# A change to a kernel

A Trainium2 kernel in raw Bass. Each change is traced through the code before it is run; then its result is given, and at the end why.

## The inputs

The reference program's inputs, by name, type and shape:

~~~text
x: float32 [4, 2048, 512]
ctx_1024: float32 [4, 77, 512]
mask_Bx1x1xS2_ik0: int32 [4, 1, 1, 77]
g_xattn: float32 [1]
g_ffn: float32 [1]
L0_xattn_Wq: float32 [512, 512]
L0_xattn_Wk: float32 [512, 512]
L0_xattn_Wv: float32 [512, 512]
L0_xattn_Wo: float32 [512, 512]
L0_ffn_w_gate: float32 [2048, 512]
L0_ffn_w_up: float32 [2048, 512]
L0_ffn_w_down: float32 [512, 2048]
~~~

## The kernel

This version passes the check below. Parts that the changes do not touch are left out, as marked.

~~~python
import concourse.bass as bass
from concourse import mybir
from contextlib import ExitStack
B, S, DM = 4, 2048, 512
NK = 77
NH, DH = 16, 32
FF = 2048
P = 128
GT = 512
TT = GT // P
NG = B * S // GT
GPB = S // GT
KC = DM // P
HC = P // DH
SROWS = HC * NK
PJ = 3
PR = -(-SROWS // PJ)
SW = (PJ - 1) * PR + P
VC = P + HC
FN = FF // GT
FK = FF // P
MAGIC = 1.5 * 2.0 ** 23
EPS = 1e-5
QSHIFT = 2.0 ** -9
TOP = 2.0 ** 14
TENSOR_ORDER = """
    A:q00 F:xq00 A:q10 F:xq10 F:gu00 A:q20 F:gu01 A:q30 F:gu02 A:s00 A:s01 F:gu03 F:xq20 A:s10 A:s11 F:xq30 F:gu10
    A:s20 A:s21 F:gu11 A:s30 A:s31 F:gu12 F:gu13 A:mT00 F:hT00 A:sc00 A:sc01 F:down00 A:sc02 F:gu20 A:sc10 A:pv00
    A:sc11 A:pv01 F:gu21 A:sc12 A:aT00 F:gu22 A:sc20 A:pv10 A:sc21 A:pv11 F:gu23 A:sc22 A:aT10 F:hT10 F:down10
    A:sc30 A:pv20 A:sc31 A:pv21 F:gu30 A:sc32 A:aT20 F:gu31 A:pv30 F:gu32 A:pv31 N:xT00 F:gu33 N:xT10 A:aT30 F:hT20
    N:xT20 F:down20 N:xT30 A:wo00 F:hT30 A:wo10 F:down30 A:wo20 A:wo30
"""
SCALAR_ORDER = """
    A:q00 F:xq00 A:q10 F:xq10 F:gu00 A:q20 F:gu01 A:q30 F:gu02 F:gu03 F:xq20 F:xq30 F:gu10 F:hq00 F:gu11 F:gu12
    F:gu13 F:hT00 F:hq10 A:sc00 A:sc01 A:sc02 F:gu20 A:sc10 A:sc11 F:gu21 A:sc12 A:aT00 F:gu22 A:sc20 A:sc21 F:gu23
    A:sc22 A:aT10 F:hT10 F:hq20 A:sc30 A:sc31 F:gu30 A:sc32 A:aT20 F:gu31 F:gu32 N:xT00 F:gu33 N:xT10 A:aT30 F:hT20
    F:hq30 N:xT20 N:xT30 F:hT30 A:zq00 A:zq10 A:zq20 A:zq30
"""
VECTOR_ORDER = """
    A:q00 A:q10 F:gu00 F:hm00 A:q20 F:gu01 F:hm01 A:q30 F:gu02 F:hm02 A:s00 A:s01 F:gu03 F:hm03 F:hs00 A:s10 A:s11
    F:gu10 F:hm10 A:s20 A:s21 F:gu11 F:hm11 A:s30 A:s31 F:gu12 F:hm12 A:mh00 F:gu13 F:hm13 F:hs10 A:mT00 A:sc00
    A:sc01 F:down00 A:sc02 F:gu20 F:hm20 A:sc10 A:pv00 A:sc11 A:pv01 F:gu21 F:hm21 A:sc12 A:aT00 F:gu22 F:hm22
    A:sc20 A:pv10 A:sc21 A:pv11 F:gu23 F:hm23 F:hs20 A:sc22 A:aT10 F:down10 A:sc30 A:pv20 A:sc31 A:pv21 N:ln00
    F:gu30 F:hm30 A:sc32 A:aT20 F:gu31 F:hm31 N:xn00 A:pv30 F:gu32 F:hm32 A:pv31 N:xT00 N:xn10 F:gu33 F:hm33 F:hs30
    N:xT10 N:xn20 A:aT30 N:xT20 N:xn30 F:down20 N:xT30 A:wo00 A:st00 A:zn00 A:za00 A:wo10 A:st10 F:down30 A:wo20
    A:st20 A:zn10 A:za10 A:wo30 A:st30 A:zn20 A:za20 A:zn30 A:za30
"""
TENSOR_FIRST = """
    A:q00 A:q10 A:q20 A:q30 A:s00 A:s01 A:s10 A:s11 A:s20 A:s21 A:s30 A:s31 A:mT00 A:sc00 A:sc01 A:sc02 A:sc10
    A:pv00 A:sc11 A:pv01 A:sc12 A:aT00 A:sc20 A:pv10 A:sc21 A:pv11 A:sc22 A:aT10 A:sc30 A:pv20 A:sc31 A:pv21 A:sc32
    A:aT20 A:pv30 A:pv31 N:xT00 N:xT10 A:aT30 N:xT20 N:xT30 A:wo00 A:wo10 A:wo20 A:wo30
"""
SCALAR_FIRST = """
    A:q00 A:q10 A:q20 A:q30 W:ws00 W:ws01 W:ws02 W:ws03 W:wr00 W:wr01 W:wr02 W:wr03 W:wt00 W:wt01 W:wt02 W:wt03
    A:sc00 A:sc01 A:sc02 A:sc10 A:sc11 A:sc12 A:aT00 A:sc20 A:sc21 A:sc22 A:aT10 A:sc30 A:sc31 A:sc32 A:aT20 N:xT00
    N:xT10 A:aT30 N:xT20 N:xT30 W:ws10 W:ws11 W:ws12 W:ws13 W:wr10 W:wr11 W:wr12 W:wr13 W:wt10 W:wt11 W:wt12 W:wt13
# ... lines 57 to 67 stand in the diff
def gated_cross_attention_and_ternary_ffn(nc, x, ctx4, mask_keys, mask_cols, mask_rows, gates, wqT, wkT, wvT, woT,
                                          wgT, wuT, wdT, ident_c, sel_c, tmask_c, bmask_c, out):
    f32, f16, bf16 = mybir.dt.float32, mybir.dt.float16, mybir.dt.bfloat16
    f8, i32, i16 = mybir.dt.float8e4, mybir.dt.int32, mybir.dt.int16
    ALU, ACT, AX = mybir.AluOpType, mybir.ActivationFunctionType, mybir.AxisListType
    RADD, RMAX = bass.bass_isa.ReduceOp.add, bass.bass_isa.ReduceOp.max
    x_v = x.rearrange("b s d -> (b s) d").rearrange("(g t p) d -> g p t d", t=TT, p=P)
    out_v = out.rearrange("b s d -> (b s) d").rearrange("(g t p) d -> g p t d", t=TT, p=P)
    ctx = ExitStack()
    with ctx:
        def sb(name, shape, dt):
            return ctx.enter_context(nc.sbuf_tensor(name, shape, dt))
        def sem(name):
            return ctx.enter_context(nc.semaphore(name))
        wq_hi, wq_lo = sb("wq_hi", [P, KC, DM], f16), sb("wq_lo", [P, KC, DM], f16)
        wo_hi, wo_lo = sb("wo_hi", [P, KC, DM], f16), sb("wo_lo", [P, KC, DM], f16)
        k_hi, k_lo = sb("k_hi", [P, B, KC, SW], f16), sb("k_lo", [P, B, KC, SW], f16)
        v_hi = sb("v_hi", [PR, B, KC, PJ, VC], f16)
        v_lo = sb("v_lo", [PR, B, KC, PJ, P], f16)
        tern = [sb(n, [P, 4 * FF], f8) for n in ("tern_gate", "tern_up", "tern_down")]
# ... lines 88 to 91 left out
        con = sb("con", [P, 40], f32)
        xbig = sb("xbig", [P, 3 * TT * DM], f32)
        xs = xbig[:, 0:2 * TT * DM].rearrange("p (u t d) -> p u t d", u=2, t=TT)
# ... lines 95 to 102 left out
        work = sb("work", [P, 5120], f32)
        p32 = work[:, 0:PJ * GT].rearrange("p (j n) -> p j n", j=PJ)
        p_hi = work[:, 1536:3072].bitcast(f16).rearrange("p (u j n) -> p u j n", u=2, j=PJ)
        p_lo = work[:, 3072:4608].bitcast(f16).rearrange("p (u j n) -> p u j n", u=2, j=PJ)
# ... lines 107 to 113 left out
        region = sb("region", [P, 4 * FF], f32)
        h = region[:, 0:2 * FF].rearrange("p (u n) -> p u n", u=2)
        hT = region[:, 2 * FF:3 * FF].bitcast(bf16).rearrange("p (u k n) -> p u k n", u=2, k=FK)
        o2 = sb("o2", [P, 2, DM], f32)
        xqT = region[:, 3 * FF:3 * FF + 1024].bitcast(bf16).rearrange("p (k n) -> p k n", k=KC)
        z = region[:, 3 * FF + 1024:].rearrange("p (u d) -> p u d", u=2)
        st1, mv1, rs1 = sb("st1", [P, TT, 6], f32), sb("mv1", [P, TT, 2], f32), sb("rs1", [P, 4, TT], f32)
        st2, mv2, rs2 = sb("st2", [P, TT, 6], f32), sb("mv2", [P, TT, 2], f32), sb("rs2", [P, TT, 4], f32)
        pace = sb("pace", [P, 1], f32)
        rcp = sb("rcp", [P, 2, 2, HC], f32)
        fs = sb("fs", [P, TT, 16], f32)
        AMAX, AQ, SQ, AQ2, CG, KAP, HMX, HCL, HAQ, HRC, HSC, HOUT = range(12)
        hmx = sb("hmx", [P, 2, FN], f32)
# ... lines 127 to 134 stand in the diff
        k_mm, v_mm, v_masked, v_split, v_blocks = (sem(n) for n in ("k_mm", "v_mm", "v_masked", "v_split", "v_blocks"))
# ... lines 136 to 141 stand in the diff
        ln1_stats, ln1_rstd, xn_ready, xT_mm, xT_hi_ready, xT_lo_ready = (
            sem(n) for n in ("ln1_stats", "ln1_rstd", "xn_ready", "xT_mm", "xT_hi_ready", "xT_lo_ready"))
        q_mm, q_hi_ready, q_lo_ready, s_mm, smax_ready, mhl_ready, mT_mm, mT_ready = (
            sem(n) for n in ("q_mm", "q_hi_ready", "q_lo_ready", "s_mm", "smax_ready", "mhl_ready", "mT_mm", "mT_ready"))
        st_mm, exp_ready, p_hi_ready, p_lo_ready, pv_mm, sum_rcp, norm_ready = (
            sem(n) for n in ("st_mm", "exp_ready", "p_hi_ready", "p_lo_ready", "pv_mm", "sum_rcp", "norm_ready"))
        aT_mm, aT_hi_ready, aT_lo_ready, wo_mm, x2_ready = (
            sem(n) for n in ("aT_mm", "aT_hi_ready", "aT_lo_ready", "wo_mm", "x2_ready"))
        ln2_stats, ln2_rstd, ln2_amax, ln2_scale, ffn_scalars, z_ready, z_norm, xqT_mm, xqT_ready = (
            sem(n) for n in ("ln2_stats", "ln2_rstd", "ln2_amax", "ln2_scale", "ffn_scalars", "z_ready", "z_norm",
                             "xqT_mm", "xqT_ready"))
        gate_mm, up_mm, z_scale, tanh_ready, silu_ready, hmul_ready, hmax_ready, hscale_ready, hq_ready, hT_mm, hT_ready = (
            sem(n) for n in ("gate_mm", "up_mm", "z_scale", "tanh_ready", "silu_ready", "hmul_ready", "hmax_ready", "hscale_ready",
                             "hq_ready", "hT_mm", "hT_ready"))
        down_mm, out_ready = sem("down_mm"), sem("out_ready")
        (GX, GF, WQM, WOM, KM, VM, S_WQ, S_WO, S_K, S_V, I_WQ, I_WO, I_K, I_V, ESC, YSC, M_G, M_U, M_D, R_G, R_U, R_D,
         CG0, KAP0, OUT0, ACC) = range(26)
        def c(i, n=1, rows=P):
            return con[0:rows, i:i + n]
        wk32, wv32, wq32, wo32 = (region[:, i * FF:(i + 1) * FF].rearrange("p (k n) -> p k n", k=KC) for i in range(4))
        ctx32 = work[:, 0:KC * B * NK].rearrange("p (k b n) -> p k b n", k=KC, b=B)
        kt32 = q32[:, 0:KC * B * NK].rearrange("p (c b n) -> p c b n", c=KC, b=B)
        v32 = aT[0:NK, :].rearrange("p (b n) -> p b n", b=B)
        vhi_t = work[0:NK, 0:1024].bitcast(f16).rearrange("p (b n) -> p b n", b=B)
        vlo_t = work[0:NK, 1024:2048].bitcast(f16).rearrange("p (b n) -> p b n", b=B)
        vhi_p = work[0:PR, 2048:5120].bitcast(f16).rearrange("p (j b n) -> p j b n", j=PJ, b=B)
        vlo_p = xbig[0:PR, 3072:6144].bitcast(f16).rearrange("p (j b n) -> p j b n", j=PJ, b=B)
# ... lines 169 to 178 left out
        bmask = sb("bmask", [PR, PJ, VC], f32)
        segments = []
        r = 0
        while r < SROWS:
            n = min(NK - r % NK, PR - r % PR)
            segments.append((r // PR, r % PR, r % NK, n))
            r += n
        ln1_sums, rstd_step, dve_loop, dve_quant, dve_ffn, ln2_halves, hout_ready = (
            sem(n) for n in ("ln1_sums", "rstd_step", "dve_loop", "dve_quant", "dve_ffn", "ln2_halves", "hout_ready"))
# ... lines 188 to 196 left out
        def _(sp):
            sp.dma_start(wk32, wkT.rearrange("(k p) n -> p k n", p=P)).then_inc(wk_in, 16)
            sp.dma_start(ctx32, ctx4.rearrange("(k p) b n -> p k b n", p=P)).then_inc(ctx_in, 16)
            for dst, src in ((ident[:, :], ident_c), (tmask[:, :], tmask_c), (bmask[:, :, :], bmask_c),
                             (mi_cols, mask_cols), (mi_keys, mask_keys), (mi_rows, mask_rows), (c(GX, 2), gates), (sel32, sel_c)):
                sp.dma_start(dst, src).then_inc(consts_in, 16)
            sp.dma_start(wv32, wvT.rearrange("(k p) n -> p k n", p=P)).then_inc(wv_in, 16)
            sp.dma_start(wq32, wqT.rearrange("(k p) n -> p k n", p=P)).then_inc(wq_in, 16)
            sp.dma_start(wo32, woT.rearrange("(k p) n -> p k n", p=P)).then_inc(wq_in, 16)
            for u in range(2):
                sp.sem_inc(out_free[u], 16)
# ... lines 208 to 236 stand in the diff
                    sp.dma_start(out_v[bass.ds(g, 1), :, t, :].rearrange("g p d -> (g p) d"), o2[:, t % 2, :]).then_inc(out_free[t % 2], 16)
            with sp.Fori(0, NG - 2) as g:
                sp.wait_ge(x2_ready, g * TT + TT)
                sp.wait_ge(x_in, g * 16 + 32)
                sp.dma_start(xs[:, bass.ds(g % 2, 1), :, :].rearrange("p u t d -> p (u t) d"),
                             x_v[bass.ds(g + 2, 1)].rearrange("g p t d -> (g p) t d")).then_inc(x_in, 16)
                store(g)
            with sp.Fori(NG - 2, NG) as g:
                store(g)
            for u in range(2):
                sp.wait_ge(out_free[u], 16 + 16 * NG * TT // 2)
        @block.gpsimd
        def _(pool):
            n_step = [0]
            def link(ins):
                n_step[0] += 1
                ins.then_inc(pool_step, 1)
                pool.wait_ge(pool_step, n_step[0])
            for b_ in (k_hi, k_lo):
                nc.gpsimd.memset(b_[:, :, :, :], 0.0).then_inc(cast_ready, 1)
            for i, value in enumerate((EPS, -0.5, 1.5)):
                nc.gpsimd.memset(lnc[:, i, :], value).then_inc(cast_ready, 1)
            pool.wait_ge(wmax_ready, 2)
            nc.gpsimd.partition_all_reduce(c(WQM, 2), c(WQM, 2), P, RMAX).then_inc(wmax_all, 1)
            pool.wait_ge(kmax_ready, 1)
            nc.gpsimd.partition_all_reduce(c(KM), c(KM), P, RMAX).then_inc(kmax_all, 1)
            def newton(ve, y, t1, t2, var, steps, last):
# ... lines 264 to 267 left out
                eps, neg_half, three_halves = (lnc[:, i, 0:n] for i in range(3))
                step(nc.gpsimd.tensor_tensor(ve, var, eps, ALU.add), 1)
                step(nc.gpsimd.tensor_tensor(y, ve, neg_half, ALU.pow), 2)
                step(nc.gpsimd.tensor_tensor(t1, y, y, ALU.mult), 3)
                step(nc.gpsimd.tensor_tensor(t2, t1, ve, ALU.mult), 4)
# ... lines 273 to 278 stand in the diff
            def ln2(g, before):
                for t in range(TT):
                    done = before + 7 * t
                    pool.wait_ge(ln2_stats, g * TT + (t + 1))
                    newton(*(rs2[:, t, i:i + 1] for i in range(4)), mv2[:, t, 1:2], done, ln2_rstd)
                    aq, cg, kap, sq = (fs[:, t, i:i + 1] for i in (AQ, CG, KAP, AQ2))
                    pool.wait_ge(ln2_scale, g * TT + (t + 1))
                    nc.gpsimd.tensor_tensor(cg, aq, c(CG0), ALU.mult).then_inc(ffn_scalars, 1)
# ... lines 287 to 306 stand in the diff
                ln2(g, g * RS + 12)
            ln2(NG - 1, (NG - 1) * RS + 6)
        @block.scalar
        def _(act):
            n_step = [0]
            def link(ins):
                n_step[0] += 1
                ins.then_inc(act_step, 1)
                act.wait_ge(act_step, n_step[0])
            act.wait_ge(consts_in, 16 * 8)
            link(nc.scalar.activation(c(GX, 2), c(GX, 2), ACT.Tanh))
            nc.scalar.activation(ident16[:, :], ident[:, :], ACT.Copy).then_inc(gate_tanh, 1)
            nc.scalar.activation(sel[:, :, :], sel32, ACT.Copy).then_inc(gate_tanh, 1)
            act.wait_ge(w_scaled, 1)
            nc.scalar.activation(wq_hi[:, :, :], wq32, ACT.Copy, scale=c(S_WQ)).then_inc(w_hi_ready, 1)
            nc.scalar.activation(wo_hi[:, :, :], wo32, ACT.Copy, scale=c(S_WO)).then_inc(w_hi_ready, 1)
            act.wait_ge(cast_ready, 2 + 3)
            act.wait_ge(k_scaled, 1)
            for hh in range(HC):
                rows = slice(hh * DH, (hh + 1) * DH)
# ... lines 327 to 333 stand in the diff
                act.wait_ge(wmean_ready, i + 1)
                nc.scalar.activation(region[:, j * FF:(j + 1) * FF], region[:, j * FF:(j + 1) * FF], ACT.Copy, bias=MAGIC,
                                     scale=c(R_G + i)).then_inc(wround_ready, 1)
            def weight_ternary(_, i, j):
                act.wait_ge(wclip_ready, 4 * i + j + 1)
                nc.scalar.activation(tern[i][:, j * FF:(j + 1) * FF], region[:, j * FF:(j + 1) * FF], ACT.Copy, bias=-MAGIC,
                                     saturate=False).then_inc(tern_ready, 1)
            def xT(g, t, _):
                act.wait_ge(xT_mm, g * TT + (t + 1))
                nc.scalar.activation(xT_hi[:, :, t * P:(t + 1) * P], pb[XBANK[t]][:, :].rearrange("p (c n) -> p c n", c=KC),
                                     ACT.Copy).then_inc(xT_hi_ready, 1)
            def q(g, cc, _):
                act.wait_ge(q_mm, g * KC + (cc + 1))
                nc.scalar.activation(q_hi[:, cc, :], pb[4 + cc][:, :], ACT.Copy, scale=QSHIFT).then_inc(q_hi_ready, 1)
            def sc(g, cc, j):
                k = g * (KC * PJ) + (cc * PJ + j + 1)
                act.wait_ge(st_mm, k)
                if cc:
# ... lines 352 to 358 stand in the diff
                nc.scalar.activation(p_hi[0:PR, cc % 2, j, :], pb[5 + j][0:PR, :], ACT.Exp, scale=c(ESC, rows=PR)).then_inc(p_hi_ready, 1)
            def a_high(g, cc, _):
                act.wait_ge(aT_mm, g * KC + (cc + 1))
                nc.scalar.activation(aT_hi[:, cc, :], pb[4][:, :], ACT.Copy).then_inc(aT_hi_ready, 1)
            def z_quant(g, t, _):
                act.wait_ge(z_scale, g * TT + (t + 1))
                nc.scalar.activation(z[:, t % 2, :], z[:, t % 2, :], ACT.Copy, bias=MAGIC,
                                     scale=fs[:, t, SQ:SQ + 1]).then_inc(z_ready, 1)
            def xq(f, t, _):
                act.wait_ge(xqT_mm, f * TT + (t + 1))
                nc.scalar.activation(xqT[:, :, t * P:(t + 1) * P],
                                     pb[3 - t % 2][:, 0:DM // 2].bitcast(i16).rearrange("p (c n) -> p c n", c=KC),
                                     ACT.Copy).then_inc(xqT_ready, 1)
            def gu(f, t, n):
# ... lines 373 to 377 left out
                nc.scalar.activation(h[:, t % 2, n * GT:(n + 1) * GT], pb[2 * (n % 2)][:, :], ACT.Tanh,
                                     scale=fs[:, t, CG:CG + 1]).then_inc(tanh_ready, 1)
            def hq(f, t, _):
                act.wait_ge(hscale_ready, f * TT + (t + 1))
                nc.scalar.activation(h[:, t % 2, :], h[:, t % 2, :], ACT.Copy, bias=MAGIC,
                                     scale=fs[:, t, HSC:HSC + 1]).then_inc(hq_ready, 1)
            def h_transposed(f, t, _):
                for half in range(2):
                    act.wait_ge(hT_mm, f * (TT * 2) + (2 * t + half + 1))
                    if half == 0 and t >= 2:
                        act.wait_ge(down_mm, f * TT + (t - 1))
                    nc.scalar.activation(hT[:, t % 2, 8 * half:8 * half + 8, :],
                                         pb[half][:, :].bitcast(i16).rearrange("p (c n) -> p c n", c=8),
                                         ACT.Copy).then_inc(hT_ready, 1)
            pieces = {"A": {"q": q, "sc": sc, "aT": a_high, "zq": z_quant}, "N": {"xT": xT},
                      "F": {"xq": xq, "gu": gu, "hq": hq, "hT": h_transposed},
                      "W": {"ws": weight_sum, "wr": weight_round, "wt": weight_ternary}}
# ... lines 395 to 403 stand in the diff
            turn(SCALAR_ORDER, "AF", NG - 1, f=NG - 2)
            turn(SCALAR_ORDER, "F", None, f=NG - 1)
        @block.vector
        def _(dve):
            n_step = [0]
            V = nc.vector
            def link(ins):
                n_step[0] += 1
                ins.then_inc(dve_step, 1)
                dve.wait_ge(dve_step, n_step[0])
            def power_scale(mx, s, inv, ready):
                link(V.tensor_scalar(mx, mx, 1e-20, None, ALU.max))
                link(V.tensor_scalar(mx.bitcast(i32), mx.bitcast(i32), 0x7F800000, None, ALU.bitwise_and))
                link(V.reciprocal(s, mx))
                link(V.tensor_scalar(s, s, TOP, None, ALU.mult))
                link(V.tensor_scalar(inv, mx, 1.0 / TOP, None, ALU.mult))
                V.memset(pace[:, :], 0.0).then_inc(ready, 1)
            dve.sem_inc(out_ready, 1)
            link(V.memset(con[:, 2:], 0.0))
            dve.wait_ge(consts_in, 16 * 8)
            link(V.tensor_scalar(keep_cols, mi_cols, 0, None, ALU.not_equal))
            link(V.tensor_scalar(drop_cols, keep_cols, -1.0, 1.0, ALU.mult, ALU.add))
            link(V.tensor_reduce(kn, keep_cols.rearrange("p (b n) -> p b n", b=B), AX.X, ALU.add))
            link(V.tensor_scalar(none_kept, kn, 0.0, None, ALU.is_equal))
            link(V.tensor_scalar(kn, kn, 1.0, None, ALU.max))
            link(V.reciprocal(kn, kn))
            link(V.tensor_scalar(w_keys, mi_keys, 0, None, ALU.not_equal))
            link(V.tensor_tensor(w_keys, w_keys, none_kept[0:NK, :], ALU.add))
            link(V.tensor_scalar(w_rows, mi_rows, 0, None, ALU.not_equal))
            link(V.tensor_tensor(w_rows.rearrange("p (j b) -> p j b", j=PJ), w_rows.rearrange("p (j b) -> p j b", j=PJ),
                                 none_kept[0:PR, :].unsqueeze(1).to_broadcast([PR, PJ, B]), ALU.add))
            dve.wait_ge(wq_in, 32)
            V.tensor_reduce(c(WQM), wq32, AX.XY, ALU.max, apply_absolute_value=True).then_inc(wmax_ready, 1)
            V.tensor_reduce(c(WOM), wo32, AX.XY, ALU.max, apply_absolute_value=True).then_inc(wmax_ready, 1)
            dve.wait_ge(wmax_all, 1)
            power_scale(c(WQM, 2), c(S_WQ, 2), c(I_WQ, 2), w_scaled)
            keep4 = keep_cols.rearrange("p (b n) -> p b n", b=B)
            drop4 = drop_cols.rearrange("p (b n) -> p b n", b=B)
            for cc in range(KC):
                dve.wait_ge(k_mm, cc + 1)
                src = pb[cc][:, 0:B * NK].rearrange("p (b n) -> p b n", b=B)
                ins = V.tensor_tensor(kt32[:, cc], src, keep4, ALU.mult)
            link(ins)
            link(V.tensor_reduce(ksum, kt32, AX.X, ALU.add))
            link(V.tensor_tensor(ksum, ksum, kn.unsqueeze(1).to_broadcast([P, KC, B]), ALU.mult))
            for cc in range(KC):
                ins = V.tensor_tensor(kfix[:, cc], drop4, ksum[:, cc, :].unsqueeze(2).to_broadcast([P, B, NK]), ALU.mult)
            link(ins)
# ... lines 452 to 460 stand in the diff
                dve.wait_ge(v_mm, b + 1)
# ... lines 462 to 477 stand in the diff
            def qstep(ins, n):
                ins.then_inc(dve_quant, 1)
                dve.wait_ge(dve_quant, n)
            def fstep(ins, n):
                ins.then_inc(dve_ffn, 1)
                dve.wait_ge(dve_ffn, n)
            def x_tile(g, t):
                return xs[:, bass.ds(g % 2, 1), t, :].rearrange("p u d -> p (u d)")
            def weight_mean(_, i, __):
                dve.wait_ge(wsum_quarter, 4 * (i + 1))
                V.tensor_reduce(c(M_G + i), c(ACC + 4 * i, 4), AX.X, ALU.add).then_inc(wsum_ready, 1)
                dve.wait_ge(wsum_all, i + 1)
                link(V.tensor_scalar(c(M_G + i), c(M_G + i), 1.0 / (DM * FF), EPS, ALU.mult, ALU.max))
                V.reciprocal(c(R_G + i), c(M_G + i)).then_inc(wmean_ready, 1)
                if i == 2:
# ... lines 493 to 498 stand in the diff
                                ALU.max, ALU.min).then_inc(wclip_ready, 1)
            def ln1(g, _, __):
                dve.wait_ge(x_in, g * 16 + 16)
                for t in range(TT):
                    ins = V.bn_stats(st1[:, t, :], x_tile(g, t))
                ins.then_inc(ln1_sums, 1)
                dve.wait_ge(ln1_sums, g + 1)
                V.memset(pace[:, :], 0.0)
                for t in range(TT):
                    ins = V.bn_aggr(mv1[:, t, :], st1[:, t, :])
                ins.then_inc(ln1_stats, 1)
            def norm_tile(g, t, _):
# ... lines 511 to 514 left out
                V.tensor_scalar(xn[:, t % 2, :], x_tile(g, t), mv1[:, t, 0:1], rs1[:, 1, t:t + 1],
                                ALU.subtract, ALU.mult).then_inc(xn_ready, 1)
            def xT_low(g, t, _):
                dve.wait_ge(xT_hi_ready, g * TT + (t + 1))
                V.tensor_tensor(xT_lo[:, :, t * P:(t + 1) * P], pb[XBANK[t]][:, :].rearrange("p (c n) -> p c n", c=KC),
                                xT_hi[:, :, t * P:(t + 1) * P], ALU.subtract).then_inc(xT_lo_ready, 1)
            def q_low(g, cc, _):
                dve.wait_ge(q_hi_ready, g * KC + (cc + 1))
                V.scalar_tensor_tensor(q_lo[:, cc, :], pb[4 + cc][:, :], QSHIFT, q_hi[:, cc, :],
                                       ALU.mult, ALU.subtract).then_inc(q_lo_ready, 1)
            def s_max(g, t, half):
                for cc in (2 * half, 2 * half + 1):
                    dve.wait_ge(s_mm, g * (TT * KC) + (t * KC + cc + 1))
                    V.tensor_reduce(nmax[:, t, HC * cc:HC * (cc + 1)],
                                    pb[4 + cc][:, 0:SROWS].rearrange("p (h n) -> p h n", h=HC), AX.X, ALU.max,
                                    negate=True).then_inc(smax_ready, 1)
            def m_split(g, _, __):
                dve.wait_ge(smax_ready, g * (TT * KC) + TT * KC)
                step(V.tensor_copy(mhl[:, :, 0, :], nmax[:, :, :]), g * DS + 1)
                V.tensor_tensor(mhl[:, :, 1, :], nmax[:, :, :], mhl[:, :, 0, :], ALU.subtract).then_inc(mhl_ready, 1)
            def m_blocks(g, _, __):
                dve.wait_ge(mT_mm, g + 1)
                V.tensor_tensor(mT[:, :, :], pb[4][:, 0:64].bitcast(bf16).unsqueeze(1).to_broadcast([P, TT, P]),
                                tmask[:, :].unsqueeze(2).to_broadcast([P, TT, P]), ALU.mult).then_inc(mT_ready, 1)
            def p_low(g, cc, j):
# ... lines 540 to 542 left out
                V.tensor_tensor(p_lo[0:PR, cc % 2, j, :], p32[0:PR, j, :], p_hi[0:PR, cc % 2, j, :],
                                ALU.subtract).then_inc(p_lo_ready, 1)
            def normalise(g, cc, hf):
                dve.wait_ge(pv_mm, g * (KC * 2) + (cc * 2 + hf + 1))
                src = pb[4][:, 0:2 * VC].rearrange("p (t n) -> p t n", t=2)
                step(V.reciprocal(rcp[:, hf, :, :], src[:, :, P:VC]), g * DS + (2 + 2 * cc + hf))
                V.tensor_tensor(at32[:, cc % 2, 2 * hf:2 * hf + 2, :].rearrange("p t (h d) -> p t h d", h=HC),
                                src[:, :, 0:P].rearrange("p t (h d) -> p t h d", h=HC),
                                rcp[:, hf, :, :].unsqueeze(3).to_broadcast([P, 2, HC, DH]), ALU.mult).then_inc(norm_ready, 1)
            def a_low(g, cc, _):
                dve.wait_ge(aT_hi_ready, g * KC + cc + 1)
                V.tensor_tensor(aT_lo[:, cc, :], pb[4][:, :], aT_hi[:, cc, :], ALU.subtract).then_inc(aT_lo_ready, 1)
            def residual(g, t, _):
# ... lines 556 to 558 left out
                V.scalar_tensor_tensor(x2[:, t, :], pb[4 + t][:, :], c(YSC), x_tile(g, t), ALU.mult, ALU.add).then_inc(x2_ready, 1)
# ... lines 560 to 565 left out
            def z_norm_tile(g, t, _):
                if first(g) and t == 0:
                    dve.wait_ge(tern_ready, 12)
# ... lines 569 to 571 left out
                V.tensor_scalar(z[:, t % 2, :], x2[:, t, :], mv2[:, t, 0:1], rs2[:, t, 1:2], ALU.subtract, ALU.mult).then_inc(z_norm, 1)
# ... lines 573 to 579 left out
            def gu(f, t, n):
# ... lines 581 to 583 left out
                V.scalar_tensor_tensor(ht, ht, 1.0, pb[2 * (n % 2)][:, :], ALU.add, ALU.mult).then_inc(silu_ready, 1)
# ... lines 585 to 591 left out
            def h_scale(f, t, _):
# ... lines 593 to 602 left out
            def output(f, t, _):
                dve.wait_ge(hout_ready, f * TT + (t + 1))
                dve.wait_ge(down_mm, f * TT + (t + 1))
                dve.wait_ge(out_free[t % 2], f * (16 * TT // 2) + 16 * (t // 2 + 1))
                V.scalar_tensor_tensor(o2[:, t % 2, :], pb[2][:, :], fs[:, t, HOUT:HOUT + 1], x2[:, t, :],
                                       ALU.mult, ALU.add).then_inc(out_ready, 1)
            pieces = {"A": {"q": q_low, "s": s_max, "mh": m_split, "mT": m_blocks, "sc": p_low, "pv": normalise, "aT": a_low,
# ... lines 610 to 638 stand in the diff
            turn(VECTOR_ORDER, "AF", NG - 1, f=NG - 2)
            turn(VECTOR_ORDER, "F", None, f=NG - 1)
        @block.tensor
        def _(pe):
            T = nc.tensor
            def mm3(dst, a_hi_, a_lo_, b_hi_, b_lo_, first, last):
                T.matmul(dst, a_hi_, b_hi_, start=first, stop=False)
                T.matmul(dst, a_hi_, b_lo_, start=False, stop=False)
                return T.matmul(dst, a_lo_, b_hi_, start=False, stop=last)
            pe.wait_ge(wk_in, 16)
            pe.wait_ge(ctx_in, 16)
            for cc in range(KC):
                for k in range(KC):
                    ins = T.matmul(pb[cc][:, 0:B * NK].rearrange("p (b n) -> p b n", b=B), wk32[:, k, cc * P:(cc + 1) * P],
                                   ctx32[:, k, :, 0:NK], start=(k == 0), stop=(k == KC - 1))
                ins.then_inc(k_mm, 1)
            pe.wait_ge(wv_in, 16)
            for b in range(B):
                for k in range(KC):
                    ins = T.matmul(pb[4 + b][0:NK, :], ctx32[:, k, b, 0:NK], wv32[:, k, :], start=(k == 0), stop=(k == KC - 1))
# ... lines 659 to 661 left out
            def keys(which, g, cc, lo, n):
                return which[:, batch_of(g), cc, lo:lo + n].rearrange("p b n -> p (b n)")
            def vals(which, g, cc, j):
                return which[:, batch_of(g), cc, j, :].rearrange("p b n -> p (b n)")
            def xT(g, t, _):
# ... lines 667 to 669 left out
                elif not first(g):
                    pe.wait_ge(p_hi_ready, (g - 1) * (KC * PJ) + ((KC - 1) * PJ + t + 1))
# ... lines 672 to 674 left out
            def q(g, cc, _):
# ... lines 676 to 679 left out
                for k in range(KC):
                    cols = slice(cc * P, (cc + 1) * P)
                    ins = mm3(pb[4 + cc][:, :], wq_hi[:, k, cols], wq_lo[:, k, cols], xT_hi[:, k, :], xT_lo[:, k, :], k == 0, k == KC - 1)
                ins.then_inc(q_mm, 1)
            def s(g, t, half):
                for cc in (2 * half, 2 * half + 1):
# ... lines 686 to 689 left out
                    T.matmul(pb[4 + cc][:, 0:SROWS], q_hi[:, cc, t * P:(t + 1) * P], keys(k_hi, g, cc, 0, SROWS),
                             start=True, stop=True).then_inc(s_mm, 1)
            def m_transpose(g, _, __):
                pe.wait_ge(mhl_ready, g + 1)
                T.transpose(pb[4][:, 0:64].bitcast(bf16), mhl[:, :, :, :].rearrange("p t u h -> p (t u h)"), ident16[:, :]).then_inc(mT_mm, 1)
            def scores(g, cc, j):
                if cc:
                    pe.wait_ge(p_hi_ready, g * (KC * PJ) + (cc * PJ + j + 1 - PJ))
                elif j == 0:
                    pe.wait_ge(mT_ready, g + 1)
                dst = pb[5 + j][:, :]
                mm3(dst, keys(k_hi, g, cc, j * PR, P), keys(k_lo, g, cc, j * PR, P), q_hi[:, cc, :], q_lo[:, cc, :], True, False)
                T.matmul(dst, sel[:, cc, j * PR:j * PR + P], mT[:, :, :].rearrange("p t n -> p (t n)"),
                         start=False, stop=True).then_inc(st_mm, 1)
# ... lines 704 to 710 stand in the diff
                else:
                    pe.wait_ge(norm_ready, g * (KC * 2) + (cc * 2 + 1))
                for t in (2 * hf, 2 * hf + 1):
                    o = (t % 2) * VC
                    tok = slice(t * P, (t + 1) * P)
                    for j in range(PJ):
                        hi = p_hi[0:PR, cc % 2, j, tok]
                        T.matmul(pb[4][:, o:o + VC], hi, vals(v_hi, g, cc, j), start=(j == 0), stop=False)
                        T.matmul(pb[4][:, o:o + P], hi, vals(v_lo, g, cc, j), start=False, stop=False)
                        ins = T.matmul(pb[4][:, o:o + VC], p_lo[0:PR, cc % 2, j, tok], vals(v_hi, g, cc, j), start=False, stop=(j == PJ - 1))
                ins.then_inc(pv_mm, 1)
            def attn_transpose(g, cc, _):
# ... lines 723 to 726 left out
            def wo(g, t, _):
                if t == 0:
                    pe.wait_ge(aT_lo_ready, g * KC + KC)
                elif t == 1:
                    pe.wait_ge(xT_lo_ready, last_x(g))
                    pe.wait_ge(p_hi_ready, g * (KC * PJ) + KC * PJ)
                tok = slice(t * P, (t + 1) * P)
                for cc in range(KC):
                    ins = mm3(pb[4 + t][:, :], aT_hi[:, cc, tok], aT_lo[:, cc, tok], wo_hi[:, cc, :], wo_lo[:, cc, :], cc == 0, cc == KC - 1)
# ... lines 736 to 765 left out
            def h_transpose(f, t, _):
# ... lines 767 to 769 left out
                for half in range(2):
                    for k in range(8):
                        lo = (8 * half + k) * P
# ... lines 773 to 786 left out
            def turn(order, parts, g, n=None, f=None):
                for part, name, a, b in steps(order, parts):
                    pieces[part][name]({"A": g, "N": n, "F": f, "W": None}[part], a, b)
            pe.wait_ge(v_masked, B)
            turn(TENSOR_ORDER, "N", None, n=0)
            pe.wait_ge(q_weights, 2)
            pe.wait_ge(k_blocks, 1)
# ... lines 794 to 798 left out
def _constants():
    import numpy as np
    sel = np.zeros((P, KC, SW), np.float32)
    bmask = np.zeros((PR, PJ, VC), np.float32)
    for row in range(SROWS):
# ... lines 804 to 809 left out
    return np.eye(P, dtype=np.float32), sel, tmask, bmask
def kernel(x, ctx_1024, mask_Bx1x1xS2_ik0, g_xattn, g_ffn, L0_xattn_Wq, L0_xattn_Wk, L0_xattn_Wv, L0_xattn_Wo,
# ... lines 812 to 820 left out
    rows = np.concatenate([heads, np.zeros((B, PR * PJ - SROWS), mask.dtype)], 1)
    ctxT = np.asarray(ctx_1024).transpose(2, 0, 1)
    ident, sel, tmask, bmask = _constants()
# ... lines 824 to 845 left out
~~~

## The check

Each version is built for the chip and then run in the instruction-level simulator with its race detector on. The run must end, and the outputs must be finite and agree with the reference within bounds. A version can fail by a data race, a semaphore race, a deadlock, NaN or inf, wrong values, a read of memory that it has not written, or a refusal by the build. The simulator fills memory that was never written with NaN and refuses most reads of bytes that still belong to an earlier tile.

## Change 1, to the kernel above

~~~diff
--- before.py
+++ after.py
@@ -57,11 +57,12 @@
     W:ws20 W:ws21 W:ws22 W:ws23 W:wr20 W:wr21 W:wr22 W:wr23 W:wt20 W:wt21 W:wt22 W:wt23 A:zq00 A:zq10 A:zq20 A:zq30
 """
 VECTOR_FIRST = """
-    A:q00 A:q10 A:q20 A:q30 W:wm00 W:wc00 W:wc01 W:wc02 W:wc03 N:ln00 A:s00 A:s01 A:s10 A:s11 A:s20 A:s21 A:s30
-    A:s31 A:mh00 A:mT00 A:sc00 A:sc01 A:sc02 A:sc10 A:pv00 A:sc11 A:pv01 A:sc12 A:aT00 A:sc20 A:pv10 A:sc21 A:pv11
-    A:sc22 A:aT10 A:sc30 A:pv20 A:sc31 A:pv21 A:sc32 A:aT20 N:xn00 A:pv30 A:pv31 N:xT00 N:xn10 N:xT10 N:xn20 A:aT30
-    N:xT20 N:xn30 N:xT30 A:wo00 A:st00 W:wm10 W:wc10 W:wc11 W:wc12 W:wc13 W:wm20 W:wc20 W:wc21 W:wc22 W:wc23 A:zn00
-    A:za00 A:wo10 A:st10 A:wo20 A:st20 A:zn10 A:za10 A:wo30 A:st30 A:zn20 A:za20 A:zn30 A:za30
+    A:q00 A:q10 A:q20 A:q30 W:vb00 W:vb10 W:vb20 W:vb30 W:wm00 W:wc00 W:wc01 W:wc02 W:wc03 N:ln00 A:s00 A:s01 A:s10
+    A:s11 A:s20 A:s21 A:s30 A:s31 A:mh00 A:mT00 A:sc00 A:sc01 A:sc02 A:sc10 A:pv00 A:sc11 A:pv01 A:sc12 A:aT00
+    A:sc20 A:pv10 A:sc21 A:pv11 A:sc22 A:aT10 A:sc30 A:pv20 A:sc31 A:pv21 A:sc32 A:aT20 N:xn00 A:pv30 A:pv31 N:xT00
+    N:xn10 N:xT10 N:xn20 A:aT30 N:xT20 N:xn30 N:xT30 A:wo00 A:st00 W:wm10 W:wc10 W:wc11 W:wc12 W:wc13 W:wm20 W:wc20
+    W:wc21 W:wc22 W:wc23 A:zn00 A:za00 A:wo10 A:st10 A:wo20 A:st20 A:zn10 A:za10 A:wo30 A:st30 A:zn20 A:za20 A:zn30
+    A:za30
 """
 def steps(order, parts):
     return [(w[0], w[2:-2], int(w[-2]), int(w[-1])) for w in order.split() if w[0] in parts]
@@ -127,8 +128,7 @@
         lnc = sb("lnc", [P, 3, TT], f32)
         pb = [ctx.enter_context(nc.psum_tensor(f"bank{i}", [P, 512], f32)) for i in range(8)]
         consts_in, wq_in, wk_in, wv_in, ctx_in = (sem(n) for n in ("consts_in", "wq_in", "wk_in", "wv_in", "ctx_in"))
-        tern_in, x_in, out_free = sem("tern_in"), sem("x_in"), [sem(f"out_free{u}") for u in range(2)]
-        vp_in = sem("vp_in")
+        x_in, out_free = sem("x_in"), [sem(f"out_free{u}") for u in range(2)]
         dve_step, act_step, pool_step = sem("dve_step"), sem("act_step"), sem("pool_step")
         wmax_ready, wmax_all, kmax_ready, kmax_all, vmax_ready, vmax_all = (
             sem(n) for n in ("wmax_ready", "wmax_all", "kmax_ready", "kmax_all", "vmax_ready", "vmax_all"))
@@ -136,6 +136,7 @@
         k_scaled, v_scaled, w_scaled, k_hi_ready, w_hi_ready, q_weights, k_blocks, attn_scales = (
             sem(n) for n in ("k_scaled", "v_scaled", "w_scaled", "k_hi_ready", "w_hi_ready", "q_weights", "k_blocks",
                              "attn_scales"))
+        tern_in, vp_in = [sem(f"tern_in{j}") for j in range(4)], [sem(f"vp_in{n}") for n in range(2)]
         wsum_quarter, wmean_ready, wround_ready = sem("wsum_quarter"), sem("wmean_ready"), sem("wround_ready")
         wsum_ready, wsum_all, wclip_ready, tern_ready, gate_tanh, cast_ready = (
             sem(n) for n in ("wsum_ready", "wsum_all", "wclip_ready", "tern_ready", "gate_tanh", "cast_ready"))
@@ -208,29 +209,25 @@
             sp.dma_start(xs[:, 0, :, :], x_v[0]).then_inc(x_in, 16)
             def weight_quarter(i, j):
                 w = (wgT, wuT, wdT)[i]
-                sp.dma_start(region[:, j * FF:(j + 1) * FF], w[:, j * FF:(j + 1) * FF]).then_inc(tern_in, 16)
+                sp.dma_start(region[:, j * FF:(j + 1) * FF], w[:, j * FF:(j + 1) * FF]).then_inc(tern_in[j], 16)
             sp.wait_ge(v_mm, B)
             weight_quarter(0, 0)
-            sp.wait_ge(tern_in, 16)
             weight_quarter(0, 1)
-            sp.wait_ge(v_split, 2)
-            for src, dst in ((vhi_t, vhi_p), (vlo_t, vlo_p)):
-                for j, row, key, n in segments:
-                    sp.dma_start(dst[row:row + n, j, :, :], src[key:key + n, :, :]).then_inc(vp_in, 16)
-            for i in range(3):
+            sp.wait_ge(q_weights, 1)
+            weight_quarter(0, 2)
+            sp.wait_ge(q_weights, 2)
+            weight_quarter(0, 3)
+            for n, (src, dst) in enumerate(((vhi_t, vhi_p), (vlo_t, vlo_p))):
+                sp.wait_ge(v_split, n + 1)
+                for j, row, key, rows in segments:
+                    sp.dma_start(dst[row:row + rows, j, :, :], src[key:key + rows, :, :]).then_inc(vp_in[n], 16)
+            sp.wait_ge(v_blocks, B + 1)
+            sp.wait_ge(x_in, 16)
+            sp.dma_start(xs[:, 1, :, :], x_v[1]).then_inc(x_in, 16)
+            for i in (1, 2):
                 for j in range(4):
-                    if 4 * i + j < 2:
-                        continue
-                    if i == 0:
-                        sp.wait_ge(q_weights, j - 1)
-                    else:
-                        sp.wait_ge(tern_ready, 4 * (i - 1) + j + 1)
-                    sp.wait_ge(tern_in, 16 * (4 * i + j))
+                    sp.wait_ge(tern_ready, 4 * (i - 1) + j + 1)
                     weight_quarter(i, j)
-                    if 4 * i + j == 3:
-                        sp.wait_ge(v_blocks, 2)
-                        sp.wait_ge(x_in, 16)
-                        sp.dma_start(xs[:, 1, :, :], x_v[1]).then_inc(x_in, 16)
             def store(g):
                 for t in range(TT):
                     sp.wait_ge(out_ready, g * TT + (t + 2))
@@ -273,6 +270,9 @@
                 step(nc.gpsimd.tensor_tensor(t1, t2, neg_half, ALU.mult), 5)
                 step(nc.gpsimd.tensor_tensor(t1, t1, three_halves, ALU.add), 6)
                 nc.gpsimd.tensor_tensor(y, y, t1, ALU.mult).then_inc(last, 1)
+            def weight_sum(i):
+                pool.wait_ge(wsum_ready, i + 1)
+                nc.gpsimd.partition_all_reduce(c(M_G + i), c(M_G + i), P, RADD).then_inc(wsum_all, 1)
             def ln1(g, done):
                 pool.wait_ge(ln1_stats, g + 1)
                 newton(*(rs1[:, i, :] for i in range(4)), mv1[:, :, 1], done, ln1_rstd)
@@ -287,20 +287,19 @@
                     nc.gpsimd.tensor_tensor(sq, aq, aq, ALU.mult).then_inc(rstd_step, 1)
                     pool.wait_ge(rstd_step, done + 7)
                     nc.gpsimd.tensor_tensor(kap, sq, c(KAP0), ALU.mult).then_inc(ffn_scalars, 1)
-            ln1(0, 0)
             pool.wait_ge(vmax_ready, 1)
             nc.gpsimd.partition_all_reduce(c(VM), c(VM), P, RMAX).then_inc(vmax_all, 1)
+            ln1(0, 0)
+            weight_sum(0)
             pool.wait_ge(consts_in, 16 * 8)
-            pool.wait_ge(vp_in, 16 * 2 * len(segments))
+            pool.wait_ge(vp_in[1], 16 * len(segments))
             for b in range(B):
                 ins = nc.gpsimd.tensor_tensor(v_lo[:, b, :, :, :], vlo_p[:, :, b, :].rearrange("p j (c n) -> p c j n", c=KC),
                                               bmask[:, :, 0:P].unsqueeze(1).to_broadcast([PR, KC, PJ, P]), ALU.mult)
             ins.then_inc(v_blocks, 1)
-            for i in range(3):
-                pool.wait_ge(wsum_ready, i + 1)
-                nc.gpsimd.partition_all_reduce(c(M_G + i), c(M_G + i), P, RADD).then_inc(wsum_all, 1)
-                if i == 0:
-                    ln1(1, 6)
+            ln1(1, 6)
+            weight_sum(1)
+            weight_sum(2)
             ln2(0, 12)
             with pool.Fori(1, NG - 1) as g:
                 ln1(g + 1, g * RS + 6)
@@ -327,7 +326,7 @@
                 nc.scalar.activation(k_hi[rows, :, :, hh * NK:(hh + 1) * NK], kt32[rows].rearrange("p c b n -> p b c n"),
                                      ACT.Copy, scale=con[rows, S_K:S_K + 1]).then_inc(k_hi_ready, 1)
             def weight_sum(_, i, j):
-                act.wait_ge(tern_in, 16 * (4 * i + j + 1))
+                act.wait_ge(tern_in[j], 16 * (i + 1))
                 nc.scalar.activation(tern[i][:, j * FF:(j + 1) * FF], region[:, j * FF:(j + 1) * FF], ACT.Abs,
                                      saturate=False, accum_out=c(ACC + 4 * i + j)).then_inc(wsum_quarter, 1)
             def weight_round(_, i, j):
@@ -352,7 +351,7 @@
                     act.wait_ge(p_lo_ready, k - PJ)
                 elif j == 0 and first(g):
                     act.wait_ge(attn_scales, 1)
-                    act.wait_ge(v_blocks, 2)
+                    act.wait_ge(v_blocks, B + 1)
                 nc.scalar.activation(p32[0:PR, j, :], pb[5 + j][0:PR, :], ACT.Exp, scale=c(ESC, rows=PR)).then_inc(exp_ready, 1)
                 if j == 0 and cc >= 2:
                     act.wait_ge(pv_mm, g * (KC * 2) + 2 * (cc - 1))
@@ -395,9 +394,9 @@
             def turn(order, parts, g, n=None, f=None):
                 for part, name, a, b in steps(order, parts):
                     pieces[part][name]({"A": g, "N": n, "F": f, "W": None}[part], a, b)
-            turn(SCALAR_ORDER, "N", None, n=0)
             act.wait_ge(v_scaled, 1)
             nc.scalar.activation(vhi_t, v32, ACT.Copy, scale=c(S_V, rows=NK)).then_inc(v_split, 1)
+            turn(SCALAR_ORDER, "N", None, n=0)
             turn(SCALAR_FIRST, "ANW", 0, n=1)
             with act.Fori(1, NG - 1) as g:
                 turn(SCALAR_ORDER, "ANF", g, n=g + 1, f=g - 1)
@@ -452,9 +451,6 @@
             kflat, kfix_flat = q32[:, 0:KC * B * NK], aT[:, 0:KC * B * NK]
             link(V.tensor_tensor(kflat, kflat, kfix_flat, ALU.add))
             V.tensor_reduce(c(KM), kflat, AX.X, ALU.max, apply_absolute_value=True).then_inc(kmax_ready, 1)
-            for n, (w, hi, lo, s_) in enumerate(((wq32, wq_hi, wq_lo, S_WQ), (wo32, wo_hi, wo_lo, S_WO))):
-                dve.wait_ge(w_hi_ready, n + 1)
-                V.scalar_tensor_tensor(lo[:, :, :], w, c(s_), hi[:, :, :], ALU.mult, ALU.subtract).then_inc(q_weights, 1)
             dve.wait_ge(kmax_all, 1)
             power_scale(c(KM), c(S_K), c(I_K), k_scaled)
             for b in range(B):
@@ -462,16 +458,6 @@
                 V.tensor_scalar(v32[:, b, :], pb[4 + b][0:NK, :], w_keys[:, b:b + 1], None, ALU.mult).then_inc(v_masked, 1)
             dve.wait_ge(v_masked, B)
             V.tensor_reduce(c(VM, rows=NK), aT[0:NK, :], AX.X, ALU.max, apply_absolute_value=True).then_inc(vmax_ready, 1)
-            for hh in range(HC):
-                rows = slice(hh * DH, (hh + 1) * DH)
-                dve.wait_ge(k_hi_ready, hh + 1)
-                cols = slice(hh * NK, (hh + 1) * NK)
-                for b in range(B):
-                    ins = V.scalar_tensor_tensor(k_lo[rows, b, :, cols], kt32[rows, :, b, :], con[rows, S_K:S_K + 1],
-                                                 k_hi[rows, b, :, cols], ALU.mult, ALU.subtract)
-            ins.then_inc(k_blocks, 1)
-            link(V.tensor_tensor(c(ESC), c(I_WQ), c(I_K), ALU.mult))
-            V.tensor_scalar(c(ESC), c(ESC), DH ** -0.5 / QSHIFT, None, ALU.mult).then_inc(attn_scales, 1)
             def step(ins, n):
                 ins.then_inc(dve_loop, 1)
                 dve.wait_ge(dve_loop, n)
@@ -493,6 +479,10 @@
                     link(V.tensor_scalar(c(CG0), c(M_G), 0.5, None, ALU.mult))
                     link(V.tensor_tensor(c(KAP0), c(CG0), c(M_U), ALU.mult))
                     link(V.tensor_tensor(c(OUT0), c(M_D), c(GF), ALU.mult))
+            def value_blocks(_, b, __):
+                dve.wait_ge(vp_in[0], 16 * len(segments))
+                V.tensor_tensor(v_hi[:, b, :, :, 0:P], vhi_p[:, :, b, :].rearrange("p j (c n) -> p c j n", c=KC),
+                                bmask[:, :, 0:P].unsqueeze(1).to_broadcast([PR, KC, PJ, P]), ALU.mult).then_inc(v_blocks, 1)
             def weight_clip(_, i, j):
                 dve.wait_ge(wround_ready, 4 * i + j + 1)
                 V.tensor_scalar(region[:, j * FF:(j + 1) * FF], region[:, j * FF:(j + 1) * FF], MAGIC - 1.0, MAGIC + 1.0,
@@ -610,29 +600,37 @@
                             "wo": residual, "st": ln2_tile, "zn": z_norm_tile, "za": z_amax},
                       "N": {"ln": ln1, "xn": norm_tile, "xT": xT_low},
                       "F": {"gu": gu, "hm": h_amax, "hs": h_scale, "down": output},
-                      "W": {"wm": weight_mean, "wc": weight_clip}}
+                      "W": {"vb": value_blocks, "wm": weight_mean, "wc": weight_clip}}
             def turn(order, parts, g, n=None, f=None):
                 for part, name, a, b in steps(order, parts):
                     pieces[part][name]({"A": g, "N": n, "F": f, "W": None}[part], a, b)
-            ln1(0, 0, 0)
+            for n, (w, hi, lo, s_) in enumerate(((wq32, wq_hi, wq_lo, S_WQ), (wo32, wo_hi, wo_lo, S_WO))):
+                dve.wait_ge(w_hi_ready, n + 1)
+                V.scalar_tensor_tensor(lo[:, :, :], w, c(s_), hi[:, :, :], ALU.mult, ALU.subtract).then_inc(q_weights, 1)
             dve.wait_ge(vmax_all, 1)
             power_scale(c(VM), c(S_V), c(I_V), v_scaled)
-            turn(VECTOR_ORDER.replace("N:ln00", ""), "N", None, n=0)
             V.memset(vhi_p[PR - PR % 32:PR, PJ - 1, :, :], 0.0)
             link(V.memset(vlo_p[PR - PR % 32:PR, PJ - 1, :, :], 0.0))
+            ln1(0, 0, 0)
+            for hh in range(HC):
+                rows = slice(hh * DH, (hh + 1) * DH)
+                dve.wait_ge(k_hi_ready, hh + 1)
+                cols = slice(hh * NK, (hh + 1) * NK)
+                for b in range(B):
+                    ins = V.scalar_tensor_tensor(k_lo[rows, b, :, cols], kt32[rows, :, b, :], con[rows, S_K:S_K + 1],
+                                                 k_hi[rows, b, :, cols], ALU.mult, ALU.subtract)
+            ins.then_inc(k_blocks, 1)
             dve.wait_ge(v_split, 1)
             V.scalar_tensor_tensor(vlo_t, v32, c(S_V, rows=NK), vhi_t, ALU.mult, ALU.subtract).then_inc(v_split, 1)
+            turn(VECTOR_ORDER.replace("N:ln00", ""), "N", None, n=0)
+            link(V.tensor_tensor(c(ESC), c(I_WQ), c(I_K), ALU.mult))
+            V.tensor_scalar(c(ESC), c(ESC), DH ** -0.5 / QSHIFT, None, ALU.mult).then_inc(attn_scales, 1)
             link(V.tensor_tensor(c(YSC), c(I_WO), c(I_V), ALU.mult))
             dve.wait_ge(gate_tanh, 2)
             link(V.tensor_tensor(c(YSC), c(YSC), c(GX), ALU.mult))
             for j in range(PJ):
                 V.tensor_tensor(v_hi[:, :, :, j, P:VC], bmask[:, j, P:VC].unsqueeze(1).unsqueeze(1).to_broadcast([PR, B, KC, HC]),
                                 w_rows[:, j * B:(j + 1) * B].unsqueeze(2).unsqueeze(3).to_broadcast([PR, B, KC, HC]), ALU.mult)
-            dve.wait_ge(vp_in, 16 * 2 * len(segments))
-            for b in range(B):
-                ins = V.tensor_tensor(v_hi[:, b, :, :, 0:P], vhi_p[:, :, b, :].rearrange("p j (c n) -> p c j n", c=KC),
-                                      bmask[:, :, 0:P].unsqueeze(1).to_broadcast([PR, KC, PJ, P]), ALU.mult)
-            ins.then_inc(v_blocks, 1)
             turn(VECTOR_FIRST, "ANW", 0, n=1)
             with dve.Fori(1, NG - 1) as g:
                 turn(VECTOR_ORDER, "ANF", g, n=g + 1, f=g - 1)
@@ -704,7 +702,7 @@
             def weighted(g, cc, hf):
                 if hf == 0:
                     if cc == 0 and first(g):
-                        pe.wait_ge(v_blocks, 2)
+                        pe.wait_ge(v_blocks, B + 1)
                     pe.wait_ge(p_lo_ready, g * (KC * PJ) + (cc * PJ + PJ))
                     if cc:
                         pe.wait_ge(aT_lo_ready, g * KC + cc)
~~~

### Trace

**Step 1. Hunks in order.**
- VECTOR_FIRST: adds W:vb00 to W:vb30 after A:q30.
- Semaphores: `tern_in` becomes four, `vp_in` becomes two, indexed by quarter and by hi/lo.
- sync: `region` quarters 0 to 3 load on `v_mm` and `q_weights`. The copies into `vhi_p` now wait for `v_split` 1 and those into `vlo_p` for 2. The x group 1 load waits for `v_blocks` B+1.
- gpsimd: `weight_sum(i)` is split out, the `VM` reduction goes before `ln1(0, 0)`, and `v_lo` waits on `vp_in[1]`.
- scalar: `tern_in[j]` waits, `v_blocks` B+1 in `sc`, and `vhi_t` before the N turn.
- vector: the `q_weights`, `k_lo` and ESC blocks move later. The memsets of `vhi_p` and `vlo_p` move before `ln1`. `value_blocks` becomes four pieces.
- tensor: `weighted` waits for `v_blocks` B+1.

**Step 2. `tern_in[j]` counts.** Quarter j of weight i is load number i+1 on its own semaphore, and `act.wait_ge(tern_in[j], 16 * (i + 1))` asks 16, 32, 48. For i=1, j=0 the load follows `tern_ready` ≥ 1, which follows the first load's wait, so two loads of one quarter are never in flight together. The last, i=2, j=3, waits for `tern_ready` 8 and brings `tern_in[3]` to 48. The counts agree.

**Step 3. Do the early quarters overwrite live weights?** Quarters 0 and 1 hold `wk32` and `wv32`; `sp.wait_ge(v_mm, B)` follows the last matmuls that read them, and the skill's TensorE page states that matmuls complete in program order. Quarter 2 holds `wq32`, read by `WQM`, by `wq_hi` and by the first `q_weights` instruction, which itself waits for `w_hi_ready` 1. Quarter 3 is the same with `wo32` and count 2. These loads are ordered.

**Step 4. Can the new order deadlock?** Vector reaches `vmax_ready` after `v_masked`. gpsimd has already done wmax and kmax, then serves `vmax_all` without waiting for `ln1_stats`. Vector issues `q_weights` (needs `w_hi_ready`, early on scalar), then `vmax_all`, then `v_scaled`. Scalar writes `vhi_t` and only then enters N. `k_lo` needs `k_hi_ready`, which scalar gives before `v_scaled`. Pool's `weight_sum(0)` needs `wsum_ready` from wm00, which follows the vb pieces; those need only `vp_in[0]`. Pool then does `v_lo`, so `v_blocks` reaches 4 + 1 = 5 and sync loads x group 1, which N:ln00 needs. wm00 itself waits for `wsum_all` 1, which pool gives before waiting for `vp_in[1]`. No cycle appears.

**Step 5. Does `v_blocks` B+1 = 5 name all producers?** Four increments come from `value_blocks` b=0..3 and one from pool's last `v_lo`. The total is exactly 5, so reaching it needs every one. The x group 1 load covers `xbig` columns 2048 to 4095, and `vlo_p` starts at 3072; `vlo_p`'s reader, pool, is inside the count. The first write of `p32` over `vhi_t` also waits for 5, after both sets of copies. Sound.

**Step 6. `kt32` and `v32` lifetimes.** The reads of `kt32` in `k_lo` now come later, but tensor waits for `k_blocks` 1 before the first q matmul, and `q_hi` waits on `q_mm`. `vlo_t` reads `v32` on vector before the first attention turn. Whether `xn` or `xT_hi` shares columns of `xbig` or `work` lies in left-out lines; nothing is claimed about it.

**Step 7. Are the memsets of the padding rows still before the copies?** The vector order is now:

`power_scale(c(VM), c(S_V), c(I_V), v_scaled)`
`V.memset(vhi_p[PR - PR % 32:PR, PJ - 1, :, :], 0.0)`
`link(V.memset(vlo_p[PR - PR % 32:PR, PJ - 1, :, :], 0.0))`

SROWS = 4·77 = 308 and PR = ceil(308/3) = 103. PR % 32 = 7, so the memsets cover rows 96 to 102 of j = 2.

The segments run to r = 307. For j = 2 they start at r = 206: n = min(77 − 52, 103) = 25 gives rows 0 to 24, then r = 231 with n = min(77, 78) = 77 gives rows 25 to 101. So the last copy writes rows 25 to 101 of j = 2 and shares rows 96 to 101 with the memset. The memset must land first, or valid value rows become zero.

**Step 8. What orders the `vhi_p` memset against that copy?** Sync's copy waits for `v_split` ≥ 1. Its first increment is scalar's `nc.scalar.activation(vhi_t, v32, ...).then_inc(v_split, 1)`, since vector's own increment waits for `v_split` 1. That activation waits for `v_scaled` 1, raised by the `pace` memset at the end of `power_scale`. The `vhi_p` memset stands after that increment on vector and carries no increment. The other sync waits, `v_mm` B and `q_weights` 1 and 2, are met by instructions issued before it.

The chain from `v_scaled` to scalar to `v_split` to sync thus never passes through the memset. The `link` on the `vlo_p` memset raises `dve_step`, which sync does not wait on. Before the change sync waited for `v_split` 2, raised by vector after both memsets, which gave the order. The new wait for n = 0 drops it. Two writes to the same bytes, one by vector and one by a DMA, are unordered.

**Step 9. Is the same true of `vlo_p`?** Its copies wait for `v_split` 2, raised by vector's `vlo_t` instruction, which follows the linked memset and its wait. That pair is ordered.

**Step 10. Is a sharing of `vp_in[0]` harmful?** All copies of one half share a semaphore, but readers wait for the full `16 * len(segments)`, so partial counts mislead nobody.

**Step 11. Weighing.** The one finding is the `vhi_p` memset against the copy of rows 25 to 101 at j = 2. By time the scalar pass and the DMA latency probably let the memset finish first, so values may come out right; yet no semaphore states that order, and a race detector that goes by ordering should report it on any schedule. No deadlock or refusal was found ahead of it. The forecast is a data race.

Verdict before the run: it fails with a data race (chance of passing: 6 in 100).

### Result

The version failed with a data race.

~~~text
RaceCondition: Single-core race (core 0)
WRITE(work) without proper synchronization with prior op WRITE(work) which is DVE instruction #51, but this WRITE is only synchronized with DVE instructions through #50. The current op is SDMA packets on HWDGE queue of SP (qSPDynamicHW) engines 0,1,2,3,4,5,6,7,8,9,10 (#23 on engine 0).
Prior Instruction I-1367 : DVE Memset out=[dt.uint32@work_set+495616:[[5120, 7], [1, 1024]]] mode=Const constant=0 
Current Instruction I-81 :  SP DMACopy out=[dt.float16@work_set+264192:[[10240, 77], [1, 2048]]] in=[dt.float16@work_set:[[10240, 77], [1, 2048]]] queue=qSPDynamicHW mode=Copy oob_is_err=True cce_op=AluOpType.bypass single_packet=False ant_dge_precooked=False  update:S[vp_in0]+=16
~~~

## Trying a fix

Step 8 found this: the prior op, DVE #51, is the `vhi_p` memset (7 rows, `work`); the current op is SP's 77-row copy raising `vp_in0`, synchronized only through #50, the `v_scaled` increment. The memset must precede that increment.

~~~diff
--- before.py
+++ after.py
@@ -609,7 +609,7 @@
                 V.scalar_tensor_tensor(lo[:, :, :], w, c(s_), hi[:, :, :], ALU.mult, ALU.subtract).then_inc(q_weights, 1)
             dve.wait_ge(vmax_all, 1)
-            power_scale(c(VM), c(S_V), c(I_V), v_scaled)
             V.memset(vhi_p[PR - PR % 32:PR, PJ - 1, :, :], 0.0)
             link(V.memset(vlo_p[PR - PR % 32:PR, PJ - 1, :, :], 0.0))
+            power_scale(c(VM), c(S_V), c(I_V), v_scaled)
             ln1(0, 0, 0)
             for hh in range(HC):
~~~

Both memsets now stand before the `pace` memset that raises `v_scaled`, so scalar's `v_split` increment and the copies after it follow them. `power_scale` waits on no other engine, so the memsets lose no cross-engine order, and `link` still counts consecutively. The copies remain split by `vp_in`. The remaining risk is a hidden overlap of `xbig` or `work` views in left-out lines, which could surface as a second race; a pass is likely. Chance of passing: 86 in 100.

The patched version passed the check.

The pass confirms that the order before `v_scaled` was what the check missed, and no second race showed; the patched version was not run on a chip. The patch cures the fault and keeps the change's early copies. It orders slightly more than needed: scalar's `vhi_t` pass now also follows the `vlo_p` memset, which step 9 found ordered already. Moving the `vhi_p` memset alone would do by the code.

## Why change 1 failed

Two writes to the same bytes by different engines need proper synchronization, as the message puts it, here a semaphore chain between them; the code shows that the chain misses the memset. In the passing kernel vector raised the second count of `v_split` after the linked memsets, and SP waited for it. On a chip nothing holds the memset back from zeroing landed value rows; the skill's architecture page calls unsynced concurrent access a real hazard. Whether the timing would show it was not run.

The trace in hindsight. Step 8 decided it: "The chain from `v_scaled` to scalar to `v_split` to sync thus never passes through the memset." Step 7 supplied the shared rows, and both hold.

Step 6 left the sharing of `xn` and `xT_hi` open because those lines are left out; the patched version passed with it unchanged. Step 11's view that the memset probably lands first is a guess; the runs settle only that the order was missing. The failing run stopped at this race, and the pass of the patched version tests no other step alone.

To carry over. When a change lowers the count a DMA waits for, list every earlier write and read of the DMA's destination, memsets of padding rows included, and every earlier write of its source. Check that each is still ordered before the DMA, for example by some chain that ends in a wait or an explicit drain ahead of it.
